# A change to a kernel

A Trainium2 kernel in raw Bass for eight cores. Each change is traced through the code before it is run; then its result is given, and at the end why.

## The inputs

From the reference program:

~~~python
kernel_name = 'mk_recurrent_d1_jaxref_r8_26de62'
~~~

The reference program's inputs, by name, type and shape, before any split over the cores:

~~~text
L0_attn_hidden_states: float32 [2, 1024, 512]
L0_attn_up_w: float32 [128, 512]
L0_attn_gate_w: float32 [128, 512]
L0_attn_local_point: float32 [128]
L0_attn_local_approx_output: float32 [512, 128]
L0_attn_fuse_weight: float32 [512, 128, 6]
L0_attn_discount_factor: float32 [6]
L0_attn_ffn_gate_w: float32 [1248, 512]
L0_attn_ffn_up_w: float32 [1248, 512]
L0_attn_ffn_down_w: float32 [512, 1248]
L0_ffn_gate_t: int32 [1792, 512]
L0_ffn_up_t: int32 [1792, 512]
L0_ffn_down_t: int32 [512, 1792]
L0_ffn_gate_s: float32 [1792]
L0_ffn_up_s: float32 [1792]
L0_ffn_down_s: float32 [512]
~~~

## The kernel

This version passes the check below.

~~~python
import math
from contextlib import ExitStack
import concourse.bass as bass
from concourse import mybir
P = 128
F32 = mybir.dt.float32
F32R = mybir.dt.float32r
F16 = mybir.dt.float16
I32 = mybir.dt.int32
ALU = mybir.AluOpType
ACT = mybir.ActivationFunctionType
CORES = 8
ALL_ROWS = 2048
ROWS = ALL_ROWS // CORES
RT = ROWS // P
H = 512
KT = H // P
S = 128
G = 6
FA, FB = 1792, 1248
JA = FA // P
JB = (FB + P - 1) // P
CW = KT * P
CHUNK = 3 * CW
GATE, UP, DOWN = PARTS = tuple(slice(i * CW, (i + 1) * CW) for i in range(3))
ORDER = "BBBABAABAABAABABAABAAAAB"
UNITS = len(ORDER)
NTH = [ORDER[:u].count(ORDER[u]) for u in range(UNITS)]
UNIT_A = [u for u in range(UNITS) if ORDER[u] == "A"]
UNIT_B = [u for u in range(UNITS) if ORDER[u] == "B"]
assert len(UNIT_A) == JA and len(UNIT_B) == JB
RAW = 6
INTS = 4
WD = 4
WB = 4
HB = 3
WARM = 23
SPLIT = 3
assert ORDER[:SPLIT] == "B" * SPLIT
TERM_AFTER = {u: n // 2 for n, u in enumerate(UNIT_A) if n % 2 == 0}
FUSE_AFTER = {u: n // 2 for n, u in enumerate(UNIT_A) if n % 2 == 1}
PROJECTION, DISTANCE = slice(0, CW), slice(CW, 2 * CW)
PROJECTION_HALVES = (slice(0, CW // 2), slice(CW // 2, CW))
DISTANCE_HALVES = (slice(CW, CW + CW // 2), slice(CW + CW // 2, 2 * CW))
LOCAL_PARTS = DISTANCE_HALVES + (PROJECTION,)
XS = 2.0 ** 11
HALF = H // 2
EPS = 1e-5
KEEP = 2.5
RESULTS = ((0, slice(0, H)), (1, slice(0, HALF)), (1, slice(HALF, H)))
WIDE = 4
GSC, USC, LP, DISC = 0, JA, 2 * JA, 2 * JA + 1
VEC = 2 * JA + 1 + G
def build(nc, x, wA, wB, wlocal, wfuse, vec, dscale, out):
    with ExitStack() as ctx:
        def sb(name, shape, dt):
            return ctx.enter_context(nc.sbuf_tensor(name, shape, dt))
        def psum(name):
            return ctx.enter_context(nc.psum_tensor(name, [P, 512], F32))
        def sem(name):
            return ctx.enter_context(nc.semaphore(name))
        xrow = sb("xrow", [P, RT, H], F32)
        xn = sb("xn", [P, RT, H], F32)
        res = xn
        xhi = sb("xhi", [P, KT, ROWS], F32R)
        xlo = sb("xlo", [P, KT, ROWS], F32R)
        xhi16 = sb("xhi16", [P, KT, ROWS], F16)
        xlo16 = sb("xlo16", [P, KT, ROWS], F16)
        bn = sb("bn", [P, RT, 6], F32)
        mv = sb("mv", [P, RT, 2], F32)
        negm = sb("negm", [P, 1], F32)
        rstd = sb("rstd", [P, RT], F32)
        eps = sb("eps", [P, 1], F32)
        unused = sb("unused", [P, 2], F32)
        ident = sb("ident", [P, P], F32)
        idle = sb("idle", [P, ROWS], F16)
        raw = sb("raw", [P, RAW, CHUNK], F32)
        wint = sb("wint", [P, INTS, 2 * CW], F16)
        wdown = sb("wdown", [P, WD, CW], F32R)
        whi = sb("whi", [P, WB, CHUNK], F32R)
        wlo = sb("wlo", [P, WB, CHUNK], F32R)
        lraw = sb("lraw", [P, 2 * CW], F32)
        lhi = sb("lhi", [P, 2 * CW], F32R)
        llo = sb("llo", [P, 2 * CW], F32R)
        fraw = sb("fraw", [P, G + 1, H], F32)
        fuse_flat = fraw[:, :, :].rearrange("p m h -> p (m h)")
        fhi = sb("fhi", [P, G + 1, H], F32R)
        flo = sb("flo", [P, G + 1, H], F32R)
        vecs = sb("vecs", [P, VEC], F32)
        em = sb("em", [P, G], F32)
        euler = sb("euler", [P, G], F32)
        minus = sb("minus", [P, G], F32)
        dsb = sb("dsb", [P, H], F32)
        sg = sb("sg", [P, 2, ROWS], F32)
        h32 = sb("h32", [P, 2, ROWS], F32)
        hhi = sb("hhi", [P, HB, ROWS], F32R)
        hlo = sb("hlo", [P, HB, ROWS], F32R)
        up = sb("up", [P, 2, ROWS], F32)
        delta = sb("delta", [P, ROWS], F32)
        near = sb("near", [P, ROWS], F32)
        thi = sb("thi", [P, G + 1, ROWS], F32R)
        tlo = sb("tlo", [P, G + 1, ROWS], F32R)
        g = lraw[:, :].rearrange("p (i h) -> p i h", i=RT)
        late = sb("late", [P, H], F32)
        pair = [(psum(f"gate{i}"), psum(f"up{i}")) for i in range(2)]
        turned = ctx.enter_context(nc.psum_tensor("turned", [P, KT, 512], F32))
        acc_a = [turned[:, i, :] for i in range(RT)]
        acc_b = [turned[:, RT + i, :] for i in range(RT)]
        last_banks = [bank[:, 0:HALF] for bank in pair[1]]
        s_x = [sem(f"s_x{i}") for i in range(RT)]
        s_vec = sem("s_vec")
        s_ds = sem("s_ds")
        s_local = [sem(f"s_local{i}") for i in range(3)]
        s_fuse = [sem(f"s_fuse{n}") for n in range(G // 2 + 1)]
        s_part = [[sem(f"s_part{u}_{p}") for p in range(3)] for u in range(SPLIT)]
        s_raw = [sem(f"s_raw{i}") for i in range(RAW)]
        s_out = [sem(f"s_out{i}") for i in range(RT + 1)]
        s_eps = sem("s_eps")
        s_idle = sem("s_idle")
        s_xhi16 = sem("s_xhi16")
        s_xlo16 = sem("s_xlo16")
        s_scales = sem("s_scales")
        s_zero = sem("s_zero")
        s_id = sem("s_id")
        s_bn = sem("s_bn")
        s_ag = sem("s_ag")
        s_sd = sem("s_sd")
        s_neg = sem("s_neg")
        s_rs = sem("s_rs")
        s_xn_pool = sem("s_xn_pool")
        s_xn_dve = sem("s_xn_dve")
        s_T = sem("s_T")
        s_xhi_act = sem("s_xhi_act")
        s_xhi_dve = sem("s_xhi_dve")
        s_xlo = sem("s_xlo")
        s_dhi = sem("s_dhi")
        s_dlo = sem("s_dlo")
        s_phi = sem("s_phi")
        s_plo = sem("s_plo")
        s_em = sem("s_em")
        s_pow = sem("s_pow")
        s_fhi = sem("s_fhi")
        s_flo = sem("s_flo")
        s_int = sem("s_int")
        s_wdown = sem("s_wdown")
        s_whi = [sem(f"s_whi{p}") for p in range(3)]
        s_wlo = [sem(f"s_wlo{p}") for p in range(3)]
        s_gate = sem("s_gate")
        s_up = sem("s_up")
        s_silu = sem("s_silu")
        s_free = sem("s_free")
        s_hhi = sem("s_hhi")
        s_hlo = sem("s_hlo")
        s_down = sem("s_down")
        s_dve = sem("s_dve")
        s_term = sem("s_term")
        s_ascaled = sem("s_ascaled")
        s_g = sem("s_g")
        s_s = sem("s_s")
        s_res = sem("s_res")
        block = ctx.enter_context(nc.Block())
        def banks(u):
            return pair[(u + 1) % 2]
        def landed(u, part):
            if u < SPLIT:
                return s_part[u][part], 16
            return s_raw[u % RAW], 16 * (u // RAW + (u % RAW >= SPLIT))
        def both(n):
            return slice(2 * n, 2 * n + 2)
        @block.sync
        def _(sp):
            def source(u):
                n = NTH[u]
                return (wA if ORDER[u] == "A" else wB)[:, n * CHUNK:(n + 1) * CHUNK]
            def target(u):
                to = raw[:, u % RAW, :]
                return to.bitcast(I32) if ORDER[u] == "A" else to
            for i in range(RT):
                sp.dma_start(xrow[:, i, :], x[i * P:(i + 1) * P, :]).then_inc(s_x[i], 16)
            for n, part in enumerate(LOCAL_PARTS):
                sp.dma_start(lraw[:, part], wlocal[:, part]).then_inc(s_local[n], 16)
            def third(u, p):
                sp.dma_start(target(u)[:, PARTS[p]], source(u)[:, PARTS[p]]).then_inc(s_part[u][p], 16)
            sp.wait_ge(s_x[0], 16)
            third(0, 0)
            third(0, 1)
            sp.dma_start(vecs[:, :], vec).then_inc(s_vec, 16)
            for u in (1, 2):
                third(u, 0)
                third(u, 1)
            third(0, 2)
            sp.dma_start(target(SPLIT), source(SPLIT)).then_inc(s_raw[SPLIT % RAW], 16)
            third(1, 2)
            third(2, 2)
            for u in range(SPLIT + 1, UNITS):
                before = u - RAW
                if before >= 0:
                    if ORDER[before] == "A":
                        sp.wait_ge(s_int, NTH[before] + 1)
                        sp.wait_ge(s_wdown, NTH[before] + 1)
                    else:
                        for p in range(3):
                            sp.wait_ge(s_wlo[p], NTH[before] + 1)
                sp.dma_start(target(u), source(u)).then_inc(s_raw[u % RAW], 16)
                if u in FUSE_AFTER and FUSE_AFTER[u] % 2 == 0:
                    m = FUSE_AFTER[u]
                    pieces = slice(m * H, min(m + 2, G + 1) * H)
                    sp.dma_start(fuse_flat[:, pieces], wfuse[:, pieces]).then_inc(s_fuse[m // 2], 16)
            sp.dma_start(dsb[:, :], dscale).then_inc(s_ds, 16)
            for n, (i, cols) in enumerate(RESULTS):
                sp.wait_ge(s_res, n + 1)
                sp.dma_start(out[i * P:(i + 1) * P, cols], res[:, i, cols]).then_inc(s_out[n], 16)
            for n in range(len(RESULTS)):
                sp.wait_ge(s_out[n], 16)
        @block.gpsimd
        def _(pool):
            pool.memset(ident[:, :], 0.0).then_inc(s_zero, 1)
            pool.wait_ge(s_zero, 1)
            pool.affine_select(out=ident[:, :], in_=ident[:, :], compare_op=ALU.not_equal, fill=1.0, base=0,
                               pattern=[[-1, P]], channel_multiplier=1).then_inc(s_id, 1)
            pool.memset(euler[:, :], math.e).then_inc(s_pow, 1)
            pool.wait_ge(s_neg, 1)
            pool.wait_ge(s_rs, 1)
            pool.tensor_scalar(xn[:, 0, 0:HALF], xrow[:, 0, 0:HALF], negm[:, 0:1], rstd[:, 0:1], ALU.add, ALU.mult)\
                .then_inc(s_xn_pool, 1)
            for n, part in enumerate(DISTANCE_HALVES):
                pool.wait_ge(s_local[n], 16)
                pool.tensor_scalar(lhi[:, part], lraw[:, part], 1.0, 1.0, ALU.mult, ALU.mult).then_inc(s_dhi, 1)
            for n, part in enumerate(DISTANCE_HALVES):
                pool.wait_ge(s_dhi, n + 1)
                pool.tensor_tensor(llo[:, part], lraw[:, part], lhi[:, part].bitcast(F32), ALU.subtract).then_inc(s_dlo, 1)
            pool.wait_ge(s_vec, 16)
            pool.tensor_scalar(minus[:, :], vecs[:, DISC:DISC + G], -1.0, 1.0, ALU.mult, ALU.mult).then_inc(s_pow, 1)
            pool.wait_ge(s_pow, 2)
            pool.tensor_tensor(minus[:, 1:G], minus[:, 1:G], vecs[:, DISC:DISC + G - 1], ALU.add).then_inc(s_pow, 1)
            pool.wait_ge(s_pow, 3)
            pool.tensor_tensor(em[:, :], euler[:, :], minus[:, :], ALU.pow).then_inc(s_em, 1)
        @block.scalar
        def _(act):
            def integers_down(u):
                a = NTH[u]
                act.wait_ge(*landed(u, 2))
                if a >= WD:
                    act.wait_ge(s_down, UNIT_A[a - WD] + 1)
                act.activation(wdown[:, a % WD, :], raw[:, u % RAW, DOWN].bitcast(I32), ACT.Copy).then_inc(s_wdown, 1)
            def weights_high(u, p):
                b = NTH[u]
                act.wait_ge(*landed(u, p))
                if b >= WB and p == 0:
                    act.wait_ge(s_down, UNIT_B[b - WB] + 1)
                act.activation(whi[:, b % WB, PARTS[p]], raw[:, u % RAW, PARTS[p]], ACT.Copy).then_inc(s_whi[p], 1)
            def fuse_high(m):
                act.wait_ge(s_fuse[m // 2], 16)
                act.activation(fhi[:, m, :], fraw[:, m, :], ACT.Copy).then_inc(s_fhi, 1)
            act.wait_ge(s_eps, 1)
            act.activation(unused[:, 0:1], eps[:, :], ACT.Sqrt)
            for i in range(RT):
                act.wait_ge(s_ag, i + 1)
                act.activation(rstd[:, i:i + 1], mv[:, i, 1:2], ACT.Sqrt, bias=eps[:, 0:1]).then_inc(s_sd, 1)
                if i == 0:
                    act.activation(negm[:, :], mv[:, 0, 0:1], ACT.Copy, scale=-1.0).then_inc(s_neg, 1)
            act.activation(unused[:, 1:2], eps[:, :], ACT.Silu)
            for k in (1, 3):
                act.wait_ge(s_T, k + 1)
                act.activation(xhi[:, k, :], turned[:, k, 0:ROWS], ACT.Copy).then_inc(s_xhi_act, 1)
            act.wait_ge(s_local[2], 16)
            for part in PROJECTION_HALVES:
                act.activation(lhi[:, part], lraw[:, part], ACT.Copy).then_inc(s_phi, 1)
            weights_high(0, 0)
            weights_high(0, 1)
            for n in range(2):
                act.wait_ge(s_xlo, n + 1)
                act.activation(xhi16[:, both(n), :], turned[:, both(n), 0:ROWS], ACT.Copy, scale=XS).then_inc(s_xhi16, 1)
            weights_high(1, 0)
            weights_high(1, 1)
            for u in range(UNITS):
                coming = ORDER[u + 2] if u + 2 < UNITS else None
                if u == UNIT_A[0]:
                    act.wait_ge(s_scales, 2)
                act.wait_ge(s_gate, u + 2)
                act.activation(sg[:, u % 2, :], banks(u)[0][:, 0:ROWS], ACT.Silu,
                               scale=vecs[:, GSC + NTH[u]:GSC + NTH[u] + 1] if ORDER[u] == "A" else 1.0).then_inc(s_silu, 1)
                if coming == "B":
                    weights_high(u + 2, 0)
                act.wait_ge(s_free, u + 2)
                if u >= HB:
                    act.wait_ge(s_down, u - HB + 1)
                act.activation(hhi[:, u % HB, :], h32[:, u % 2, :], ACT.Copy).then_inc(s_hhi, 1)
                if coming == "A":
                    integers_down(u + 2)
                if coming == "B":
                    weights_high(u + 2, 1)
                if u < SPLIT:
                    weights_high(u, 2)
                if coming == "B" and u + 2 >= SPLIT:
                    weights_high(u + 2, 2)
                if u in FUSE_AFTER:
                    fuse_high(FUSE_AFTER[u])
            for i in range(RT):
                act.wait_ge(s_ascaled, i + 1)
                act.activation(g[:, i, :], g[:, i, :], ACT.Silu).then_inc(s_g, 1)
        @block.vector
        def _(dve):
            steps = [0]
            def link(ins):
                steps[0] += 1
                ins.then_inc(s_dve, 1)
                dve.wait_ge(s_dve, steps[0])
            def stats(i):
                dve.wait_ge(s_x[i], 16)
                dve.bn_stats(bn[:, i, :], xrow[:, i, :]).then_inc(s_bn, 1)
            def aggregate(i):
                dve.wait_ge(s_bn, i + 1)
                dve.bn_aggr(mv[:, i, :], bn[:, i, :]).then_inc(s_ag, 1)
            def inverse(i):
                dve.wait_ge(s_sd, i + 1)
                dve.reciprocal(rstd[:, i:i + 1], rstd[:, i:i + 1]).then_inc(s_rs, 1)
            def normalised(i, cols):
                dve.tensor_scalar(xn[:, i, cols], xrow[:, i, cols], mv[:, i, 0:1], rstd[:, i:i + 1], ALU.subtract, ALU.mult)\
                    .then_inc(s_xn_dve, 1)
            def projection_low():
                dve.wait_ge(s_phi, 2)
                dve.tensor_tensor(llo[:, PROJECTION], lraw[:, PROJECTION], lhi[:, PROJECTION].bitcast(F32), ALU.subtract)\
                    .then_inc(s_plo, 1)
            def weights_low(u, p):
                b, part = NTH[u], PARTS[p]
                if b >= WB and p == 0:
                    dve.wait_ge(s_down, UNIT_B[b - WB] + 1)
                dve.wait_ge(s_whi[p], b + 1)
                dve.tensor_tensor(wlo[:, b % WB, part], raw[:, u % RAW, part], whi[:, b % WB, part].bitcast(F32),
                                  ALU.subtract).then_inc(s_wlo[p], 1)
            def integers(u):
                a = NTH[u]
                dve.wait_ge(*landed(u, 1))
                if a >= INTS:
                    dve.wait_ge(s_up, UNIT_A[a - INTS] + 2)
                dve.tensor_scalar(wint[:, a % INTS, :], raw[:, u % RAW, 0:2 * CW].bitcast(I32), 1.0, None, ALU.mult)\
                    .then_inc(s_int, 1)
            def fuse_low(m):
                dve.wait_ge(s_fhi, m + 1)
                dve.tensor_tensor(flo[:, m, :], fraw[:, m, :], fhi[:, m, :].bitcast(F32), ALU.subtract).then_inc(s_flo, 1)
            def local_out():
                distance, projection = banks(-1)
                dve.wait_ge(s_vec, 16)
                dve.wait_ge(s_gate, 1)
                dve.tensor_scalar(delta[:, :], distance[:, 0:ROWS], vecs[:, LP:LP + 1], None, ALU.subtract).then_inc(s_dve, 1)
                dve.wait_ge(s_up, 1)
                dve.tensor_scalar(up[:, 0, :], projection[:, 0:ROWS], 1.0, None, ALU.mult).then_inc(s_free, 1)
                steps[0] += 1
                dve.wait_ge(s_dve, steps[0])
                dve.wait_ge(s_free, 1)
            def nearby():
                link(dve.scalar_tensor_tensor(out=near[:, :], in0=delta[:, :], scalar=KEEP, in1=delta[:, :],
                                              op0=ALU.is_le, op1=ALU.mult))
                link(dve.scalar_tensor_tensor(out=near[:, :], in0=delta[:, :], scalar=-KEEP, in1=near[:, :],
                                              op0=ALU.is_ge, op1=ALU.mult))
            def term(m):
                old, new = up[:, (m + 1) % 2, :], up[:, m % 2, :]
                if m:
                    if m == 1:
                        dve.wait_ge(s_em, 1)
                    link(dve.scalar_tensor_tensor(out=new, in0=old, scalar=em[:, m - 1:m], in1=(near if m == 5 else delta)[:, :],
                                                  op0=ALU.mult, op1=ALU.mult))
                link(dve.tensor_scalar(thi[:, m, :], new, 1.0, None, ALU.mult))
                dve.tensor_tensor(tlo[:, m, :], new, thi[:, m, :].bitcast(F32), ALU.subtract).then_inc(s_term, 1)
            dve.memset(idle[:, :], 0.0).then_inc(s_idle, 1)
            dve.memset(eps[:, :], EPS).then_inc(s_eps, 1)
            stats(0)
            aggregate(0)
            stats(1)
            inverse(0)
            aggregate(1)
            dve.wait_ge(s_rs, 1)
            normalised(0, slice(HALF, H))
            inverse(1)
            dve.wait_ge(s_rs, 2)
            normalised(1, slice(0, HALF))
            normalised(1, slice(HALF, H))
            for k in (0, 2):
                dve.wait_ge(s_T, k + 1)
                dve.tensor_scalar(xhi[:, k, :], turned[:, k, 0:ROWS], 1.0, None, ALU.mult).then_inc(s_xhi_dve, 1)
            for n in range(2):
                dve.wait_ge(s_xhi_act, n + 1)
                dve.wait_ge(s_xhi_dve, n + 1)
                dve.tensor_tensor(xlo[:, both(n), :], turned[:, both(n), 0:ROWS], xhi[:, both(n), :].bitcast(F32), ALU.subtract)\
                    .then_inc(s_xlo, 1)
            projection_low()
            weights_low(0, 0)
            weights_low(0, 1)
            local_out()
            weights_low(1, 0)
            weights_low(1, 1)
            dve.wait_ge(s_vec, 16)
            for scales in (slice(GSC, GSC + JA), slice(USC, USC + JA)):
                dve.tensor_scalar(vecs[:, scales], vecs[:, scales], 1.0 / XS, None, ALU.mult).then_inc(s_scales, 1)
            dve.wait_ge(s_scales, 2)
            for u in range(UNITS):
                coming = ORDER[u + 2] if u + 2 < UNITS else None
                dve.wait_ge(s_up, u + 2)
                dve.wait_ge(s_silu, u + 1)
                dve.scalar_tensor_tensor(out=h32[:, u % 2, :], in0=banks(u)[1][:, 0:ROWS],
                                         scalar=vecs[:, USC + NTH[u]:USC + NTH[u] + 1] if ORDER[u] == "A" else 1.0,
                                         in1=sg[:, u % 2, :], op0=ALU.mult, op1=ALU.mult).then_inc(s_free, 1)
                if u == 0:
                    for n in range(2):
                        dve.wait_ge(s_xhi16, n + 1)
                        dve.scalar_tensor_tensor(out=xlo16[:, both(n), :], in0=turned[:, both(n), 0:ROWS], scalar=XS,
                                                 in1=xhi16[:, both(n), :], op0=ALU.mult, op1=ALU.subtract).then_inc(s_xlo16, 1)
                if coming == "A":
                    integers(u + 2)
                if coming == "B":
                    weights_low(u + 2, 0)
                dve.wait_ge(s_hhi, u + 1)
                dve.tensor_tensor(hlo[:, u % HB, :], h32[:, u % 2, :], hhi[:, u % HB, :].bitcast(F32), ALU.subtract)\
                    .then_inc(s_hlo, 1)
                if coming == "B":
                    weights_low(u + 2, 1)
                if u < SPLIT:
                    weights_low(u, 2)
                if coming == "B" and u + 2 >= SPLIT:
                    weights_low(u + 2, 2)
                if u == SPLIT:
                    nearby()
                if u in TERM_AFTER:
                    term(TERM_AFTER[u])
                if u in FUSE_AFTER:
                    fuse_low(FUSE_AFTER[u])
            dve.wait_ge(s_ds, 16)
            dve.wait_ge(s_down, UNIT_A[-1] + 1)
            for i in range(RT):
                dve.tensor_tensor(g[:, i, :], acc_a[i][:, :], dsb[:, :], ALU.mult).then_inc(s_ascaled, 1)
            def scaled(dst, part, i, cols):
                link(dve.tensor_tensor(dst, part, g[:, i, cols], ALU.mult))
            dve.wait_ge(s_g, RT)
            every = slice(0, H)
            for i in range(RT):
                dve.wait_ge(s_s, i + 1)
                scaled(res[:, i, :], acc_b[i][:, :], i, every)
                whole = dve.tensor_tensor(res[:, i, :], res[:, i, :], xrow[:, i, :], ALU.add)
                if i == 0:
                    whole.then_inc(s_res, 1)
                else:
                    link(whole)
            for n, (i, cols) in enumerate(RESULTS[1:]):
                dve.wait_ge(s_s, RT + n + 1)
                scaled(late[:, cols], last_banks[n], i, cols)
                dve.tensor_tensor(res[:, i, cols], res[:, i, cols], late[:, cols], ALU.add).then_inc(s_res, 1)
        @block.tensor
        def _(pe):
            def keep_warm(n):
                for _ in range(n):
                    pe.matmul(pair[1][0][:, 0:ROWS], idle[:, 0:P], idle[:, :], start=True, stop=True)
            def times(bank, w, rows, first=False, final=False):
                for k in range(KT):
                    ins = pe.matmul(bank[:, 0:ROWS], w[:, k * P:(k + 1) * P], rows[:, k, :],
                                    start=(first and k == 0), stop=(final and k == KT - 1))
                return ins
            def some(bank, w, rows, k, first=False, final=False):
                return pe.matmul(bank[:, 0:ROWS], w[:, k * P:(k + 1) * P], rows[:, k, :], start=first, stop=final)
            def local_and_first():
                distance, projection = banks(-1)
                gate, up_bank = banks(0)
                for k in range(KT):
                    pe.wait_ge(s_dhi, k // 2 + 1)
                    pe.wait_ge(s_xhi_act if k % 2 else s_xhi_dve, k // 2 + 1)
                    some(distance, lhi[:, DISTANCE], xhi, k, first=(k == 0))
                pe.wait_ge(s_dlo, 1)
                for k in (0, 1):
                    some(distance, llo[:, DISTANCE], xhi, k)
                pe.wait_ge(s_xlo, 1)
                for k in (0, 1):
                    some(distance, lhi[:, DISTANCE], xlo, k)
                pe.wait_ge(s_dlo, 2)
                for k in (2, 3):
                    some(distance, llo[:, DISTANCE], xhi, k)
                for k in range(KT):
                    pe.wait_ge(s_phi, k // 2 + 1)
                    some(projection, lhi[:, PROJECTION], xhi, k, first=(k == 0))
                pe.wait_ge(s_xlo, 2)
                some(distance, lhi[:, DISTANCE], xlo, 2)
                some(distance, lhi[:, DISTANCE], xlo, 3, final=True).then_inc(s_gate, 1)
                times(projection, lhi[:, PROJECTION], xlo)
                pe.wait_ge(s_plo, 1)
                times(projection, llo[:, PROJECTION], xhi, final=True).then_inc(s_up, 1)
                pe.wait_ge(s_whi[0], 1)
                times(gate, whi[:, 0, GATE], xhi, first=True)
                times(gate, whi[:, 0, GATE], xlo)
                pe.wait_ge(s_whi[1], 1)
                times(up_bank, whi[:, 0, UP], xhi, first=True)
                pe.wait_ge(s_wlo[0], 1)
                times(gate, wlo[:, 0, GATE], xhi, final=True).then_inc(s_gate, 1)
                times(up_bank, whi[:, 0, UP], xlo)
                pe.wait_ge(s_wlo[1], 1)
                times(up_bank, wlo[:, 0, UP], xhi, final=True).then_inc(s_up, 1)
            def gate_up(u):
                n = NTH[u]
                pe.wait_ge(s_free, u)
                gate, up_bank = banks(u)
                if ORDER[u] == "A":
                    w = wint[:, n % INTS, :]
                    pe.wait_ge(s_int, n + 1)
                    if n == 0:
                        pe.wait_ge(s_xlo16, 2)
                    times(gate, w[:, GATE], xhi16, first=True)
                    times(gate, w[:, GATE], xlo16, final=True).then_inc(s_gate, 1)
                    times(up_bank, w[:, UP], xhi16, first=True)
                    times(up_bank, w[:, UP], xlo16, final=True).then_inc(s_up, 1)
                else:
                    hi, lo = whi[:, n % WB, :], wlo[:, n % WB, :]
                    pe.wait_ge(s_wlo[0], n + 1)
                    times(gate, hi[:, GATE], xhi, first=True)
                    times(gate, hi[:, GATE], xlo)
                    times(gate, lo[:, GATE], xhi, final=True).then_inc(s_gate, 1)
                    pe.wait_ge(s_wlo[1], n + 1)
                    times(up_bank, hi[:, UP], xhi, first=True)
                    times(up_bank, hi[:, UP], xlo)
                    times(up_bank, lo[:, UP], xhi, final=True).then_inc(s_up, 1)
            def down_passes(u):
                n = NTH[u]
                if ORDER[u] == "A":
                    wd = wdown[:, n % WD, :]
                    return [(hhi, wd), (hlo, wd)]
                wd = whi[:, n % WB, DOWN]
                return [(hhi, wd), (hlo, wd), (hhi, wlo[:, n % WB, DOWN])]
            def down(u):
                n = NTH[u]
                pe.wait_ge(s_hlo, u + 1)
                if ORDER[u] == "A":
                    pe.wait_ge(s_wdown, n + 1)
                    acc, last = acc_a, n == JA - 1
                else:
                    pe.wait_ge(s_wlo[2], n + 1)
                    if n == 0:
                        pe.wait_ge(s_xlo16, 2)
                    acc, last = acc_b, False
                passes = down_passes(u)
                for i in range(RT):
                    for p, (h, w) in enumerate(passes):
                        ins = pe.matmul(acc[i][:, :], h[:, u % HB, i * P:(i + 1) * P], w,
                                        start=(n == 0 and p == 0), stop=(last and p == len(passes) - 1))
                ins.then_inc(s_down, 1)
            def taylor(bank, i, cols, terms, start, final):
                rows = slice(i * P, (i + 1) * P)
                for m in terms:
                    for p, (a, w) in enumerate(((thi, fhi), (tlo, fhi), (thi, flo))):
                        ins = pe.matmul(bank, a[:, m, rows], w[:, m, cols], start=(start and m == terms[0] and p == 0),
                                        stop=(final and m == terms[-1] and p == 2))
                return ins
            def last_down(bank, i, cols):
                rows, u = slice(i * P, (i + 1) * P), UNITS - 1
                passes = down_passes(u)
                for p, (h, w) in enumerate(passes):
                    ins = pe.matmul(bank, h[:, u % HB, rows], w[:, cols], start=False, stop=(p == len(passes) - 1))
                return ins
            pe.wait_ge(s_idle, 1)
            keep_warm(WARM)
            pe.wait_ge(s_id, 1)
            for k in (2, 3, 0, 1):
                if k < KT // 2:
                    pe.wait_ge(s_xn_pool, 1)
                else:
                    pe.wait_ge(s_xn_dve, 1)
                pe.transpose(turned[:, k, 0:P], xn[:, 0, k * P:(k + 1) * P], ident[:, :])
            for k in range(KT):
                pe.wait_ge(s_xn_dve, k // 2 + 2)
                pe.transpose(turned[:, k, P:2 * P], xn[:, 1, k * P:(k + 1) * P], ident[:, :]).then_inc(s_T, 1)
            local_and_first()
            for u in range(1, UNITS):
                gate_up(u)
                if u >= 2:
                    down(u - 2)
            down(UNITS - 2)
            pe.wait_ge(s_wlo[2], JB)
            pe.wait_ge(s_term, G + 1)
            pe.wait_ge(s_flo, G + 1)
            every = slice(0, H)
            taylor(acc_b[0], 0, every, range(G + 1), False, False)
            pe.wait_ge(s_hlo, UNITS)
            last_down(acc_b[0], 0, every).then_inc(s_s, 1)
            taylor(acc_b[1], 1, every, range(WIDE), False, True).then_inc(s_s, 1)
            pe.wait_ge(s_free, UNITS)
            for bank, (i, cols) in zip(last_banks, RESULTS[1:]):
                taylor(bank, i, cols, range(WIDE, G + 1), True, False)
                last_down(bank, i, cols).then_inc(s_s, 1)
def kernel(**inputs):
    import numpy as np
    import concourse.bacc as bacc
    from concourse.bass_utils import run_bass_kernel_spmd as run
    def pad_tiles(w, tiles):
        return np.concatenate([w, np.zeros((tiles * P - w.shape[0], w.shape[1]), w.dtype)])
    def first(w, tiles):
        return pad_tiles(w, tiles).reshape(tiles, P, KT, P).transpose(3, 0, 2, 1).reshape(P, tiles, CW)
    def second(w, tiles):
        return pad_tiles(w.T, tiles).reshape(tiles, P, H).transpose(1, 0, 2)
    def chunks(gate, up, down, tiles):
        return np.stack([first(gate, tiles), first(up, tiles), second(down, tiles)], axis=2).reshape(P, tiles * CHUNK)
    a = {k: np.asarray(v) for k, v in inputs.items()}
    shared = {
        "wA": chunks(a["L0_ffn_gate_t"], a["L0_ffn_up_t"], a["L0_ffn_down_t"], JA),
        "wB": chunks(a["L0_attn_ffn_gate_w"], a["L0_attn_ffn_up_w"], a["L0_attn_ffn_down_w"], JB),
        "wlocal": np.concatenate([first(a["L0_attn_up_w"], 1)[:, 0], first(a["L0_attn_gate_w"], 1)[:, 0]], axis=1),
        "wfuse": np.concatenate([a["L0_attn_local_approx_output"].T[:, None], a["L0_attn_fuse_weight"].transpose(1, 2, 0)],
                                axis=1).reshape(P, (G + 1) * H),
        "vec": np.concatenate([a["L0_ffn_gate_s"].reshape(JA, P).T, a["L0_ffn_up_s"].reshape(JA, P).T,
                               a["L0_attn_local_point"].reshape(P, 1),
                               np.broadcast_to(a["L0_attn_discount_factor"], (P, G))], axis=1),
        "dscale": np.broadcast_to(a["L0_ffn_down_s"], (P, H)),
    }
    shared = {k: np.ascontiguousarray(v) for k, v in shared.items()}
    rows = a["L0_attn_hidden_states"].reshape(CORES, ROWS, H)
    maps = [{"x": np.ascontiguousarray(rows[c]), **shared} for c in range(CORES)]
    nc = bacc.Bacc("TRN2", target_bir_lowering=False, num_devices=CORES)
    order = ("x", "wA", "wB", "wlocal", "wfuse", "vec", "dscale")
    args = [nc.dram_tensor(f"in_{k}", maps[0][k].shape, mybir.dt.from_np(maps[0][k].dtype), kind="ExternalInput").ap()
            for k in order]
    out = nc.dram_tensor("out", (ROWS, H), F32, kind="ExternalOutput").ap()
    build(nc, *args, out)
    r = run(nc, [{f"in_{k}": v for k, v in m.items()} for m in maps], core_ids=list(range(CORES)))
    return np.concatenate([r.results[c]["out"] for c in range(CORES)]).reshape(2, ALL_ROWS // 2, H)
~~~

## The check

Each version is built for the chip and then run in the instruction-level simulator with its race detector on. The run must end, and the outputs must be finite and agree with the reference within bounds. A version can fail by a data race, a semaphore race, a deadlock, NaN or inf, wrong values, a read of memory that it has not written, or a refusal by the build. The simulator fills memory that was never written with NaN and refuses most reads of bytes that still belong to an earlier tile.

## Change 1, to the kernel above

~~~diff
--- before.py
+++ after.py
@@ -71,7 +71,7 @@
         negm = sb("negm", [P, 1], F32)
         rstd = sb("rstd", [P, RT], F32)
         eps = sb("eps", [P, 1], F32)
-        unused = sb("unused", [P, 2], F32)
+        unused = sb("unused", [P, 6], F32)
         ident = sb("ident", [P, P], F32)
         idle = sb("idle", [P, ROWS], F16)
         raw = sb("raw", [P, RAW, CHUNK], F32)
@@ -111,8 +111,10 @@
         s_vec = sem("s_vec")
         s_ds = sem("s_ds")
         s_local = [sem(f"s_local{i}") for i in range(3)]
-        s_fuse = [sem(f"s_fuse{n}") for n in range(G // 2 + 1)]
+        s_fuse = [sem(f"s_fuse{n}") for n in range(G // 3 + 1)]
         s_part = [[sem(f"s_part{u}_{p}") for p in range(3)] for u in range(SPLIT)]
+        s_downs = sem("s_downs")
+        s_touch = sem("s_touch")
         s_raw = [sem(f"s_raw{i}") for i in range(RAW)]
         s_out = [sem(f"s_out{i}") for i in range(RT + 1)]
         s_eps = sem("s_eps")
@@ -162,6 +164,8 @@
         def banks(u):
             return pair[(u + 1) % 2]
         def landed(u, part):
+            if 0 < u < SPLIT and PARTS[part] == DOWN:
+                return s_downs, 16
             if u < SPLIT:
                 return s_part[u][part], 16
             return s_raw[u % RAW], 16 * (u // RAW + (u % RAW >= SPLIT))
@@ -190,8 +194,8 @@
                 third(u, 1)
             third(0, 2)
             sp.dma_start(target(SPLIT), source(SPLIT)).then_inc(s_raw[SPLIT % RAW], 16)
-            third(1, 2)
-            third(2, 2)
+            downs = wB.rearrange("p (n c) -> p n c", c=CHUNK)[:, 1:SPLIT, DOWN]
+            sp.dma_start(raw[:, 1:SPLIT, DOWN], downs).then_inc(s_downs, 16)
             for u in range(SPLIT + 1, UNITS):
                 before = u - RAW
                 if before >= 0:
@@ -202,10 +206,10 @@
                         for p in range(3):
                             sp.wait_ge(s_wlo[p], NTH[before] + 1)
                 sp.dma_start(target(u), source(u)).then_inc(s_raw[u % RAW], 16)
-                if u in FUSE_AFTER and FUSE_AFTER[u] % 2 == 0:
+                if u in FUSE_AFTER and FUSE_AFTER[u] % 3 == 0:
                     m = FUSE_AFTER[u]
-                    pieces = slice(m * H, min(m + 2, G + 1) * H)
-                    sp.dma_start(fuse_flat[:, pieces], wfuse[:, pieces]).then_inc(s_fuse[m // 2], 16)
+                    pieces = slice(m * H, min(m + 3, G + 1) * H)
+                    sp.dma_start(fuse_flat[:, pieces], wfuse[:, pieces]).then_inc(s_fuse[m // 3], 16)
             sp.dma_start(dsb[:, :], dscale).then_inc(s_ds, 16)
             for n, (i, cols) in enumerate(RESULTS):
                 sp.wait_ge(s_res, n + 1)
@@ -250,8 +254,11 @@
                     act.wait_ge(s_down, UNIT_B[b - WB] + 1)
                 act.activation(whi[:, b % WB, PARTS[p]], raw[:, u % RAW, PARTS[p]], ACT.Copy).then_inc(s_whi[p], 1)
             def fuse_high(m):
-                act.wait_ge(s_fuse[m // 2], 16)
+                act.wait_ge(s_fuse[m // 3], 16)
                 act.activation(fhi[:, m, :], fraw[:, m, :], ACT.Copy).then_inc(s_fhi, 1)
+            for n, w in enumerate((wlocal, wB)):
+                act.dma_start(unused[0:P // 8, 2 * n + 2:2 * n + 4], w.rearrange("(e r) c -> e r c", r=8)[:, 0, 0:2])\
+                    .then_inc(s_touch, 16)
             act.wait_ge(s_eps, 1)
             act.activation(unused[:, 0:1], eps[:, :], ACT.Sqrt)
             for i in range(RT):
@@ -266,6 +273,7 @@
             act.wait_ge(s_local[2], 16)
             for part in PROJECTION_HALVES:
                 act.activation(lhi[:, part], lraw[:, part], ACT.Copy).then_inc(s_phi, 1)
+            act.wait_ge(s_touch, 32)
             weights_high(0, 0)
             weights_high(0, 1)
             for n in range(2):
~~~

### Trace

1. The hunks, in order.
 - `unused` grows from [128, 2] to [128, 6] F32, so 8 to 24 bytes per partition.
 - `s_fuse` has `G // 3 + 1` = 3 semaphores where it had 4. `s_downs` and `s_touch` are added.
 - `landed(u, part)` returns `(s_downs, 16)` for u = 1, 2 with the DOWN part.
 - On SP, `third(1, 2)` and `third(2, 2)` become one DMA into `raw[:, 1:3, DOWN]`.
 - On SP, fuse loads go in groups of three, with `s_fuse[m // 3]`.
 - On ACT, `fuse_high` waits on `s_fuse[m // 3]`. Two small DMAs into `unused` columns 2:6 come first, signalling `s_touch`.
 - On ACT, `act.wait_ge(s_touch, 32)` stands before `weights_high(0, 0)`.

2. Space. Bytes per partition after the change:
 - xrow, xn, xhi, xlo at 4096 each are 16384. xhi16 and xlo16 add 4096, giving 20480.
 - bn 48, mv 16, negm 4, rstd 8, eps 4, unused 24 are 104. ident and idle add 1024, giving 21608.
 - raw 36864 gives 58472. wint and wdown at 8192 each give 74856. whi and wlo at 24576 each give 124008.
 - lraw, lhi, llo add 12288, giving 136296. fraw, fhi, flo at 14336 each give 179304.
 - vecs 140 and em, euler, minus 72 give 179516. dsb, sg, h32 add 6144, giving 185660.
 - hhi and hlo add 6144, giving 191804. up 2048, delta 1024, near 1024 give 195900.
 - thi and tlo add 14336, giving 210236. late 2048 gives 212284.

 The Trainium skill's SBUF page puts the usable space at about 208 KiB, so about 500 bytes remain. Rounding each small tensor up to 32 bytes would add about 164 bytes, and `unused` would occupy 32 bytes in both versions. It fits. PSUM is untouched. The semaphore count rises by one net.

3. Shape of the combined DMA. `wB` is [128, 10 * 1536], since JB = (1248 + 127) // 128 = 10. The view `"p (n c) -> p n c"` with c = 1536 is [128, 10, 1536], and `[:, 1:SPLIT, DOWN]` is [128, 2, 512]. The destination `raw[:, 1:SPLIT, DOWN]` is [128, 2, 512] F32. Do chunk and slot agree? ORDER starts "BBB", so NTH[1] = 1 and NTH[2] = 2, and slots u % 6 are 1 and 2. Chunk 1 goes to slot 1 and chunk 2 to slot 2, columns 1024:1536, the same bytes as the two removed calls. The SBUF side takes its partition from dim 0, and its second dim steps 1536 elements inside a row of 9216, so the mis-addressing of later partition steps does not arise. Both sides are F32, so the HWDGE queue has no cast to do.

4. Who waits for those bytes? The first reader of DOWN for u < 3 is `weights_high(u, 2)`, which does `act.wait_ge(*landed(u, p))`. For u = 0, `0 < u` is false and it waits on `s_part[0][2]`, which `third(0, 2)` still increments. For u = 1 and 2, `PARTS[2] == DOWN` compares equal slices and returns `(s_downs, 16)`. For parts 0 and 1 the slices differ and `s_part[u][p]` remains, fed by `third(u, 0)` and `third(u, 1)`. Does any reader still wait on `s_part[1][2]` or `s_part[2][2]`, now without an increment? `landed` is the only place that returns them, and it returns earlier. DVE's `weights_low(u, 2)` reads `raw` after `s_whi[2]` reaches b + 1, which ACT increments after its own wait. `integers(u)` and `integers_down(u)` concern A units, all with u >= 3. No orphan wait exists.

5. Slot reuse after the combined write. At u = 7 SP loads slot 1 after waiting `s_wlo[p]` >= 2 for each p. `s_wlo[2]` = 2 follows DVE's read of unit 1's DOWN, which follows ACT's read and `s_downs` = 16. At 16 the whole DMA has landed, slot 2's part included. At u = 8 slot 2 is loaded after `s_wlo[2]` >= 3. The slot 3 load has other bytes, and the gate/up thirds of slots 1 and 2 cover columns 0:1024, disjoint from 1024:1536. Ordered throughout.

6. Could the merged load create a cycle? SP issues it before the u loop with no wait in front except `s_x[0]`. ACT first needs it in iteration u = 1. Closed.

7. Fuse groups. UNIT_A has 14 entries, and the odd ones give m = 0..6. m % 3 == 0 holds for 0, 3 and 6. Pieces are blocks 0:3, 3:6 and 6:min(9, 7) = 6:7. Semaphores used are 0, 1 and 2, and three exist. `fuse_high`: m = 0, 1, 2 wait on `s_fuse[0]`; 3, 4, 5 on `s_fuse[1]`; 6 on `s_fuse[2]`. All seven blocks of `fraw` are written before `fhi` reads them, and each semaphore gets exactly 16 once. `fuse_low(m)` reads `fraw` after `s_fhi` >= m + 1, so it is covered.

8. Can a fuse load come too late and lock up? Group 1 is issued right after the load of unit UNIT_A[7], and the wait for m = 3 is in ACT's iteration for that same unit. SP's waits before that load concern unit u - 6, whose conversions ACT and DVE do in iteration u - 8. The same distances hold at u = 22 for m = 6: unit 16 is converted in iteration 14. No cycle.

9. The touch DMAs. `w.rearrange("(e r) c -> e r c", r=8)` on [128, cols] is [16, 8, cols], and `[:, 0, 0:2]` is [16, 2]. The destination `unused[0:16, 2n+2:2n+4]` is [16, 2]: columns 2:4 for n = 0 and 4:6 for n = 1, within 6. `wlocal` and `wB` are F32, as their plain loads into F32 tiles show. ACT issuing a plain DMA is HWDGE, and the outermost dim 16 on both sides gives k = 16. Both runs are eight contiguous bytes, small but legal.

10. Do they race with `unused`'s other writers? The Sqrt writes column 0 and the Silu column 1, so neither overlaps 2:6 or the other DMA. Nothing reads `unused`. The DRAM sides are read-only inputs.

11. Is `s_touch` ambiguous? Two DMAs in flight share it. The Trainium skill's DMA page warns that an intermediate threshold can be filled by the other's increments. The only wait is 32, the total of both, so it needs every increment. It also cannot hang, since both DMAs are issued at the head of ACT's stream with nothing in front. The loop variables `n` and `w` do not disturb helpers, which take their own arguments.

12. Weighing. Merged semaphores, group indices and new regions all match their waits, and arithmetic values are unchanged. The riskiest new access is ACT's read of `raw[:, 1:3, DOWN]`, closed by `return s_downs, 16` in `landed`. The next is the shared `s_touch`, closed by its wait for the full 32. The forecast is a pass.

Verdict before the run: it passes the check (chance of passing: 94 in 100).

### Result

The version passed the check. It also gave the right result on a Trainium2 chip.

## Why change 1 passed

A near version failed with a semaphore race:

~~~text
SemaphoreRace: The program ends on core 0 but no engine of the core is ordered after these semaphore increments. Wait for each on core 0 before the program ends (a plain Pool drain also waits for Pool's own DMAs):
  semaphore $120 s_touch: Activation (I-172) (incremented it to 16), Activation (I-173) (incremented it to 32)
~~~

From that version to this one:

~~~diff
--- before.py
+++ after.py
@@ -258,5 +258,6 @@
                 act.activation(fhi[:, m, :], fraw[:, m, :], ACT.Copy).then_inc(s_fhi, 1)
             for n, w in enumerate((wlocal, wB)):
-                act.dma_start(unused[0:P // 8, 2 * n + 2:2 * n + 4], w.rearrange("(e r) c -> e r c", r=8)[:, 0, 0:2]).then_inc(s_touch, 16)
+                act.dma_start(unused[0:P // 8, 2 * n + 2:2 * n + 4], w.rearrange("(e r) c -> e r c", r=8)[:, 0, 0:2])\
+                    .then_inc(s_touch, 16)
             act.wait_ge(s_eps, 1)
             act.activation(unused[:, 0:1], eps[:, :], ACT.Sqrt)
@@ -273,4 +274,5 @@
             for part in PROJECTION_HALVES:
                 act.activation(lhi[:, part], lraw[:, part], ACT.Copy).then_inc(s_phi, 1)
+            act.wait_ge(s_touch, 32)
             weights_high(0, 0)
             weights_high(0, 1)
~~~

The likeliest break was the pair of new loads that nothing uses. ACT issues two DMAs into `unused` columns 2:6, each `.then_inc(s_touch, 16)`, and no instruction reads those columns, so no data dependence ever makes an engine wait for them. The line that keeps this right is `act.wait_ge(s_touch, 32)`, before `weights_high(0, 0)`.

The near version differs only by lacking that line; its other edit merely wraps the DMA call. Its message names `s_touch`, incremented to 16 and then to 32 by Activation (I-172) and (I-173), with no engine of the core ordered after them when the program ends. The rule comes from the message: some engine of the core must be ordered after a DMA's increments before the program ends. The skill's DMA page adds that when two DMAs in flight share a semaphore, a lower threshold can be met by a mixture of both; 32 is the full count.

The other risks close as well. The merged load raises `s_downs` by 16, and `landed` returns `(s_downs, 16)` for units 1 and 2. Fuse blocks 0:3, 3:6 and 6:7 match `s_fuse[m // 3]`.

The trace in hindsight. The forecast was right. Steps 4 and 7 closed the merged loads and step 11 closed `s_touch` with the wait for 32. The recount agrees: 212284 bytes against about 208 KiB, 14 A units, 10 B units, and fuse loads at units 5, 14 and 22. Step 11 treated the wait only as a question of ambiguous counts and of hanging; it did not see that without the wait the program would end with unordered increments, which is what the near version's run shows. The simulator pass and the separate chip run settle the tight space total and the small eight-byte runs for this kernel.

To carry over. When a change adds a DMA whose data nobody reads, check that some engine still waits for its semaphore's full total before the program ends, and that the wait covers every DMA sharing that semaphore.
